# Filler matmuls in the tensor engine's opening schedule, placed between the layernorm, projection and row-spread steps

A Trainium2 kernel in raw Bass, reviewed for correctness before it was run.

## The reference

~~~python
import numpy as np
import jax
import jax.numpy as jnp
def _softmax(x, axis=-1):
    return jax.nn.softmax(x, axis=axis)
def _gelu(x):
    return jax.nn.gelu(x, approximate=True)
def _silu(x):
    return jax.nn.silu(x)
def _sigmoid(x):
    return jax.nn.sigmoid(x)
def _layernorm(x, axis=-1, eps=1e-05):
    m = jnp.mean(x, axis=axis, keepdims=True)
    v = jnp.var(x, axis=axis, keepdims=True)
    return (x - m) / jnp.sqrt(v + eps)
def _scatter_add(tgt, idx, src, axis=0):
    return tgt.at[idx].add(src)
def _segment_sum(src, seg, n):
    return jax.ops.segment_sum(src, seg, n)
kernel_name = 'mk_adj_preln_d1_adj_r2_d8f14c'
def setup_inputs(seed: int=0):
    np.random.seed(seed)
    _w = jnp.asarray
    def _rec_inputs():
        import jax
        import jax.numpy as jnp
        _gk = jax.random.key(seed)
        x = -0.0005207 + 1.001 * jax.random.normal(jax.random.fold_in(_gk, 1), (4096, 128), jnp.float32)
        _a = jax.random.bernoulli(jax.random.fold_in(_gk, 2), 0.000488281, (4096, 4096))
        _a = jnp.logical_or(_a, jnp.swapaxes(_a, -1, -2))
        _a = jnp.logical_or(_a, jnp.eye(4096, dtype=bool))
        adj = _a.astype(jnp.int32)
        return (x, adj)
    x, adj = _rec_inputs()
    def _L0_gnn_setup():
        import jax, jax.numpy as jnp
        import numpy as np
        N = 4096
        D_IN = 128
        D_OUT = 128
        NEG_INF = -9000000000000000.0
        key = jax.random.key(seed)
        k1, k2, k3, k4 = jax.random.split(key, 4)
        node_features = jax.random.normal(k1, (N, D_IN), dtype=jnp.float32)
        adjacency_matrix = jax.random.randint(k2, (N, N), 0, 2, dtype=jnp.int32)
        W = jax.random.normal(k3, (D_OUT, D_IN), dtype=jnp.float32) / np.sqrt(D_IN)
        b_W = jnp.zeros((D_OUT,), dtype=jnp.float32)
        a_vec = jax.random.normal(k4, (2 * D_OUT,), dtype=jnp.float32) / np.sqrt(2 * D_OUT)
        b_a = jnp.zeros((1,), dtype=jnp.float32)
        return {'node_features': node_features, 'adjacency_matrix': adjacency_matrix, 'W': W, 'b_W': b_W, 'a_vec': a_vec, 'b_a': b_a}
    _L0_gnn_all = _L0_gnn_setup()
    _L0_gnn_in = {k: v for k, v in _L0_gnn_all.items() if k in ('W', 'b_W', 'a_vec', 'b_a')}
    del _L0_gnn_all
    return {'x': x, 'adj': adj, 'L0_gnn_W': _L0_gnn_in['W'], 'L0_gnn_b_W': _L0_gnn_in['b_W'], 'L0_gnn_a_vec': _L0_gnn_in['a_vec'], 'L0_gnn_b_a': _L0_gnn_in['b_a']}
def reference(x, adj, L0_gnn_W, L0_gnn_b_W, L0_gnn_a_vec, L0_gnn_b_a):
    import jax
    import jax.numpy as jnp
    def _L0_gnn_ref(node_features, adjacency_matrix, W, b_W, a_vec, b_a):
        import jax, jax.numpy as jnp
        import numpy as np
        N = 4096
        D_IN = 128
        D_OUT = 128
        NEG_INF = -9000000000000000.0
        h = node_features @ W.T + b_W
        a1, a2 = (a_vec[:D_OUT], a_vec[D_OUT:])
        e = (h @ a1)[:, None] + (h @ a2)[None, :] + b_a[0]
        e = jnp.where(e > 0, e, 0.2 * e)
        scores = jnp.where(adjacency_matrix > 0, e, jnp.float32(NEG_INF))
        attention = jax.nn.softmax(scores, axis=1)
        h_prime = attention @ h
        return h_prime
    h = jnp.maximum(_layernorm(x, axis=-1), 0.0)
    x = x + _L0_gnn_ref(h, adj, L0_gnn_W, L0_gnn_b_W, L0_gnn_a_vec, L0_gnn_b_a)
    return x
_drawn_inputs = setup_inputs
def setup_inputs(seed=0):
    import zlib
    import numpy as np
    out = dict(_drawn_inputs(seed))
    spreads = {'L0_gnn_b_W': (0.0, 0.1)}
    factors = {}
    for name, (base, spread) in spreads.items():
        noise = np.random.default_rng([zlib.crc32(name.encode()), seed]).standard_normal(out[name].shape)
        drawn = base * np.exp(spread * noise) if base else spread * noise
        out[name] = jnp.asarray(drawn.astype(out[name].dtype))
    for name, factor in factors.items():
        out[name] = (out[name] * factor).astype(out[name].dtype)
    return out
~~~

## The kernel before

This version passed the check below.

Parts that the change does not touch are left out, as marked.

~~~python
import math
from contextlib import ExitStack
import concourse.bass as bass
from concourse import mybir
P = 128
ALU = mybir.AluOpType
ACT = mybir.ActivationFunctionType
F32 = mybir.dt.float32
I32 = mybir.dt.int32
BF16 = mybir.dt.bfloat16
F16 = mybir.dt.float16
AX_X = mybir.AxisListType.X
RMAX = bass.bass_isa.ReduceOp.max
LN_EPS = 1e-5
SLOPE = 0.2
NEG_INF = -9e15
SHIFT = 13 * math.log(2.0)
SHIFT_MAX = 1.9
SPREAD_MAX = 8.0
SLOPE_OUT = 1.0 - SLOPE
CEILING = 40000.0
FLOOR = 1.0
UPPER = 0xFFFFE000 - (1 << 32)
CONNECTED = 2.0 ** 120
_SETS = ((0, 4), (4, 8), (8, 16), (16, 24), (24, 32))
def gat_layer_kernel(nc, x_p, x_t, adj, adj_t, w_pack, b_W, out):
    DOUT, DIN = b_W.shape[0], x_t.shape[1]
    N = adj.shape[0]
    assert DIN == P and DOUT == P and N % P == 0
    NT = N // P
    NF = DOUT + 1
    S, T, H0, ONE, HC = 0, 1, 2, 2 + DOUT, 3 + DOUT
    WA, WT0, AV, BW, BA = DIN, DIN + 2, DIN + 2 + DOUT, DIN + 4 + DOUT, DIN + 5 + DOUT
    WIDE = DIN + 6 + DOUT
    CT = 4
    NCH = NT // CT
    GI = 8
    GC = GI * P
    NG = N // GC
    PAIRS = NT // 2
    NM = NG * PAIRS
    HELD = 5
    SLOTS = 4
    MASKS = 8
    EARLY = 1
    WARM = 8
    STEPS = 7
    INVERT_AT = 5
    SCALE_AT = 10
    ROWS_AT = (12, 14)
    REST_AT = HELD + MASKS
    STORE_AT = 6
    SETS = _SETS
    PARTS = ((0, GI), (GI, 2 * GI), (2 * GI, NT))
    FIRST_SETS = 2
    PIECES = ((0, 3), (3, 5), (5, 6), (6, 7), (7, 8))
    ENDS = 4
    STORES = NG - 1 + len(PIECES)
    X_BANK = (0, 3, 0, 3, 3, 3, 3, 3)
    H_BANK = (1, 4, 1, 4, 4, 4, 4, 4)
    G_BANK = 6
# ... lines 62 to 65 left out
    with ExitStack() as ctx:
        def sb(name, shape, dt):
            return ctx.enter_context(nc.sbuf_tensor(name, shape, dt))
        def sem(name):
            return ctx.enter_context(nc.semaphore(name))
# ... lines 71 to 74 left out
        V = sb("V", [P, NT, 2 * NF], F16)
        H = sb("H", [P, NT, HC], F32)
# ... lines 77 to 86 left out
        centre = sb("centre", [P, P], F32)
        ones = sb("ones", [P, P], F32)
        stats = sb("stats", [P, NT, 6], F32)
        mv = sb("mv", [P, NT, 2], F32)
# ... lines 91 to 115 left out
        ps = ctx.enter_context(nc.psum_tensor("ps", [P, 8, 512], F32))
        g_dram = nc.dram_tensor("g_dram", [N], F32, kind="Internal").ap()
        Z = xT[:].rearrange("p (g d) -> p g d", d=DIN)
        sums = ps[:, :, 0:3 * NF].rearrange("p b (a n) -> p b a n", a=3)
        w16 = w[:, :, :].rearrange("p a n -> p (a n)").bitcast(F16).rearrange("p (a n h) -> p a n h", a=SLOTS, h=2)
        pairs16 = pairs[:, :, :].rearrange("p a n -> p (a n)").bitcast(F16).rearrange("p (a n h) -> p a n h", a=2, h=2)
# ... lines 122 to 209 left out
        with nc.Block() as block:
# ... lines 211 to 270 left out
            def _(act):
                def relu_chunk(c):
                    act.wait_ge(centred, c + 1)
                    if c >= 2:
                        act.wait_ge(h_done, c - 1)
                    nc.scalar.activation(hT[:, (c % 2) * CT * P:(c % 2 + 1) * CT * P], ps[:, X_BANK[c], :],
                                         ACT.Relu).then_inc(relu_ready, 1)
                def take_chunk(c):
                    act.wait_ge(h_done, c + 1)
                    nc.scalar.activation(
                        H[:, c * CT:(c + 1) * CT, 0:2 + DOUT].rearrange("p (k a) n -> p k a n", k=2),
                        ps[:, H_BANK[c]:H_BANK[c] + 2, 0:2 * (2 + DOUT)].rearrange("p k (a n) -> p k a n", a=2),
                        ACT.Copy).then_inc(h_ready, 1)
                def roots_part():
# ... lines 285 to 327 left out
                act.wait_ge(wa_done, 1)
                nc.scalar.activation(wp[:, WA:WA + 2], ps[:, 5, 0:2], ACT.Copy).then_inc(wa_ready, 1)
                nc.scalar.activation(wsq[:], wp[:, WT0:WT0 + DOUT], ACT.Square,
                                     scale=(1.02 * DIN) ** 0.5).then_inc(squares_ready, 1)
# ... lines 332 to 367 left out
            def _(dve):
                step_ = chained(dve, dve_chain)
                g_ps = ps[:, G_BANK:G_BANK + 2, :].rearrange("p a n -> p (a n)")
                def weigh(m, side):
                    group, at = divmod(m, PAIRS)
# ... lines 373 to 516 left out
                dve.wait_ge(norm_summed, 1)
                nc.vector.tensor_reduce(norm[:], ps[:, 4, 0:DOUT], AX_X, ALU.max).then_inc(norm_ready, 1)
                statistics(1)
                dve.wait_ge(cc_done, 1)
                dve.wait_ge(wp_loaded, 16)
                step_(nc.vector.tensor_scalar(cc[:, 1:2], ps[:, 6, 0:1], wp[:, BA:BA + 1], None, ALU.add))
                step_(nc.vector.tensor_tensor(cc[:, 0:1], cc[:, 1:2], ps[:, 6, 1:2], ALU.add))
                nc.vector.tensor_scalar(cc[:, 1:2], cc[:, 0:1], -SLOPE_OUT, SHIFT, ALU.mult, ALU.add).then_inc(cc_ready, 1)
                dve.wait_ge(std_ready, 1)
                nc.vector.reciprocal(rstd[:, 1, 0:GI], rstd[:, 0, 0:GI]).then_inc(std_ready, 1)
                dve.wait_ge(root_ready, 1)
                step_(nc.vector.tensor_scalar(gg[:, 0:1], root[:], 1e-30, None, ALU.max))
                nc.vector.reciprocal(gg[:, 1:2], gg[:, 0:1]).then_inc(g_ready, 1)
                dve.wait_ge(g_ready, 1)
                dve.wait_ge(std_ready, 2)
                step_(nc.vector.tensor_scalar(rstd[:, 2, 0:GI], rstd[:, 1, 0:GI], gg[:, 1:2], None, ALU.mult))
                statistics(2, 0, 3)
                scores(0)
                dve.wait_ge(scores_ready, 1)
                nc.vector.tensor_reduce(tt[:, 0:1], st[:, 0:GI, T], AX_X, ALU.max).then_inc(t_limits, 1)
                statistics(2, 3, 5)
                dve.wait_ge(t_spread, 1)
                nc.vector.tensor_reduce(tx[:, 0:1], ps[:, G_BANK + 1, 0:P], AX_X, ALU.max).then_inc(t_bounds, 1)
                dve.wait_ge(t_bounds, 1)
                dve.wait_ge(cc_ready, 1)
                nc.vector.tensor_scalar(tt[:, 6:7], tx[:, 0:1], -SLOPE_OUT, cc[:, 1:2], ALU.mult, ALU.add)
                nc.vector.tensor_scalar(tt[:, 4:5], tx[:, 0:1], -SLOPE_OUT, SHIFT, ALU.mult, ALU.add)
                nc.vector.tensor_scalar(tt[:, 5:6], tx[:, 0:1], -SLOPE, SHIFT, ALU.mult, ALU.add).then_inc(shift_ready, 1)
                early_mask()
                pack(0)
                scale_weights(0)
                products(0)
                dve.wait_ge(pairs_ready, 1)
                weigh_first(0)
                lows(0)
                weigh_first(1)
                weigh(0, 1)
                statistics(2, 5, 8)
                weigh(1, 0)
                weigh(1, 1)
                products(1)
                lows(1)
                scores(1)
                weigh(2, 0)
                weigh(2, 1)
                pack(1)
                scale_weights(1)
                statistics(3)
                weigh(3, 0)
                weigh(3, 1)
                statistics(4)
                dve.wait_ge(pairs_ready, 2)
                weigh(4, 0)
                weigh(4, 1)
                weigh(5, 0)
                weigh(5, 1)
                weigh(6, 0)
                scores(2)
                weigh(6, 1)
                scale_weights(2)
                pack(2)
                weigh(7, 0)
                weigh(7, 1)
                dve.wait_ge(pairs_ready, 3)
                nc.vector.transpose(gT[:], pairs[:, 0, :]).then_inc(gT_ready, 1)
                for m in range(8, NM):
                    group, at = divmod(m, PAIRS)
                    past = group - 1
                    weigh(m, 0)
                    if past >= 0 and at == INVERT_AT:
                        inverse_sums(past)
                    weigh(m, 1)
                    if past == 0 and at == 3:
                        dve.wait_ge(scores_ready, 3)
                        nc.vector.tensor_reduce(tt[:, 2:3], st[:, :, T], AX_X, ALU.max)
                        nc.vector.tensor_reduce(tt[:, 3:4], st[:, :, T], AX_X, ALU.min, negate=True).then_inc(t_limits, 1)
                    if past >= 0 and at in ROWS_AT:
                        add_rows(past, ROWS_AT.index(at))
                for i in range(len(PIECES)):
                    if i == len(PIECES) - 1:
                        check_sums()
                        check_last()
                    inverse_last(i)
                    rows(i)
                dve.wait_ge(bad_ready, 5)
                nc.vector.tensor_scalar(flag[:], bad[:, NT + 4:NT + 5], 1.0, None, ALU.add).then_inc(flag_ready, 1)
            @block.gpsimd
            def _(pool):
                step = chained(pool, pool_chain)
                nc.gpsimd.memset(ones[:], 1.0).then_inc(ones_set, 1)
                nc.gpsimd.memset(zero_col[:], 0.0).then_inc(constants_ready, 1)
                nc.gpsimd.memset(ident[:], 0.0).then_inc(constants_ready, 1)
                nc.gpsimd.memset(eps_col[:], LN_EPS)
                nc.gpsimd.memset(powers[:], -0.5).then_inc(constants_ready, 1)
                def deviations(first, end):
                    r = slice(SETS[first][0], SETS[end - 1][1])
                    pool.wait_ge(stats_ready, end - FIRST_SETS)
                    nc.gpsimd.tensor_tensor(spread[:, 0, r], stats[:, r, 2], stats[:, r, 5], ALU.add)
                    step(nc.gpsimd.tensor_tensor(spread[:, 1, r], stats[:, r, 1], stats[:, r, 4], ALU.subtract))
                    step(nc.gpsimd.tensor_tensor(spread[:, 2, r], spread[:, 1, r], spread[:, 1, r], ALU.mult))
                    nc.gpsimd.tensor_scalar(spread[:, 0, r], spread[:, 0, r], 1.0 / DIN, LN_EPS, ALU.mult, ALU.add)
                    step(nc.gpsimd.tensor_scalar(spread[:, 2, r], spread[:, 2, r], 0.25, None, ALU.mult))
                    step(nc.gpsimd.tensor_tensor(spread[:, 3, r], spread[:, 0, r], spread[:, 2, r], ALU.add))
                    step(nc.gpsimd.tensor_tensor(rstd[:, 1, r], spread[:, 3, r], powers[:, 0:r.stop - r.start], ALU.pow))
                    pool.wait_ge(g_ready, 1)
                    nc.gpsimd.tensor_scalar(rstd[:, 2, r], rstd[:, 1, r], gg[:, 1:2], None, ALU.mult).then_inc(rstd_ready, 1)
                def add_b(i):
                    if i < FIRST_SETS:
                        pool.wait_ge(var_ready, i + 1)
                    else:
                        pool.wait_ge(stats_ready, i - FIRST_SETS + 1)
                    pool.wait_ge(b_row_loaded, 16)
                    for g in range(*SETS[i], 4):
                        ins = nc.gpsimd.tensor_tensor(x_sb[:, g:g + 4, :], x_sb[:, g:g + 4, :],
                                                      b_row[:].rearrange("p (a n) -> p a n", a=1).to_broadcast([P, 4, DIN]),
                                                      ALU.add)
                    ins.then_inc(xb_ready, 1)
                def halves(c, k0=0, k1=CT):
                    r = slice(c * CT + k0, c * CT + k1)
                    part = 1 if c < 4 else 2
                    pool.wait_ge(scaled_ready, part + 1)
                    pool.wait_ge(ones_ready, part + 1)
                    pool.wait_ge(h_ready, c + 1)
                    if c < 4:
                        pool.wait_ge(low_ready, c - 1)
                    by = evr[:, r].rearrange("p (n a) -> p n a", a=1).to_broadcast([P, k1 - k0, NF])
                    nc.gpsimd.tensor_tensor(V[:, r, 0:NF], H[:, r, H0:HC], by, ALU.mult)
                    step(nc.gpsimd.tensor_tensor(prod[:, c % 2, k0:k1, :], H[:, r, H0:HC], by, ALU.mult))
                    nc.gpsimd.tensor_tensor(V[:, r, NF:2 * NF], prod[:, c % 2, k0:k1, :], V[:, r, 0:NF],
                                            ALU.subtract).then_inc(v_ready, 1)
                deviations(2, 3)
                halves(2)
                halves(3)
                deviations(3, 5)
                halves(4, 0, 2)
                halves(4, 2, 4)
                for c in range(5, NCH):
                    halves(c)
                for i in range(len(SETS)):
                    add_b(i)
                pool.wait_ge(t_limits, 2)
                nc.gpsimd.partition_all_reduce(tx[:, 1:3], tt[:, 2:4], P, RMAX).then_inc(t_limits, 1)
                pool.wait_ge(t_limits, 3)
                step(nc.gpsimd.tensor_tensor(tt[:, 8:9], tx[:, 1:2], tx[:, 2:3], ALU.add))
                step(nc.gpsimd.tensor_tensor(tt[:, 9:10], tx[:, 1:2], tx[:, 0:1], ALU.subtract))
                nc.gpsimd.tensor_scalar(bad[:, NT:NT + 1], tt[:, 8:9], SPREAD_MAX, -1.0, ALU.is_le, ALU.mult)
                nc.gpsimd.tensor_scalar(bad[:, NT + 1:NT + 2], tt[:, 9:10], SHIFT_MAX, -1.0, ALU.is_le,
                                        ALU.mult).then_inc(gate_ready, 1)
                pool.wait_ge(bad_ready, 4)
                nc.gpsimd.partition_all_reduce(bad[:, NT + 4:NT + 5], bad[:, NT + 2:NT + 3], P,
                                               RMAX).then_inc(bad_ready, 1)
            @block.tensor
            def _(pe):
                def centre_chunk(c):
                    pe.wait_ge(xt_loaded[c], 16)
                    if c >= 2:
                        pe.wait_ge(relu_ready, c - 1 if c < 4 else c)
                    nc.tensor.matmul(ps[:, X_BANK[c], :], centre[:], xT[:, c * CT * P:(c + 1) * CT * P],
                                     start=True, stop=True).then_inc(centred, 1)
                def h_chunk(c):
                    pe.wait_ge(relu_ready, c + 1)
                    if c >= 2:
                        pe.wait_ge(h_ready, c - 1 if c < 4 else c)
                    for j in range(CT):
                        at = (j % 2) * (2 + DOUT)
                        tile = (c % 2) * CT + j
                        last = nc.tensor.matmul(ps[:, H_BANK[c] + j // 2, at:at + 2 + DOUT],
                                                hT[:, tile * P:(tile + 1) * P], wp[:, WA:WA + 2 + DOUT], start=(j % 2 == 0),
                                                stop=(j % 2 == 1), skip_group_check=True)
                    last.then_inc(h_done, 1)
                def products(m, k0, k1):
                    group, at = divmod(m, PAIRS)
                    if k0 == 0 and m < PAIRS:
                        if m < 4:
                            pe.wait_ge(low_ready, m // 2 + 1)
                        else:
                            pe.wait_ge(v_ready, m // 2 - 1 if m <= 8 else m // 2)
                    for side in range(2):
                        jt = 2 * at + side
                        if m == 0 and side == 0:
                            pe.wait_ge(w_begun, 1)
                        elif k0 == 0:
                            pe.wait_ge(w_ready, 2 * m + side + 1)
                        for k in range(k0, k1):
                            if m == 0 and side == 0 and k == CT:
                                pe.wait_ge(w_ready, 1)
                            col = side * GC + k * P
                            bank, a = sums_at(group, k)
                            nc.tensor.matmul(sums[:, bank, a, :], w16[:, m % SLOTS, col:col + P, 1], V[:, jt, 0:NF],
                                             start=(jt == 0 and a == 0), stop=False, skip_group_check=True)
                            nc.tensor.matmul(sums[:, bank, a, :], w16[:, m % SLOTS, col:col + P, 1], V[:, jt, NF:2 * NF],
                                             start=False, stop=False, skip_group_check=True)
                            last = nc.tensor.matmul(sums[:, bank, a, :], w16[:, m % SLOTS, col:col + P, 0], V[:, jt, 0:NF],
                                                    start=False, stop=(jt == NT - 1), skip_group_check=True)
                    return last
                def whole(m):
                    products(m, 0, GI).then_inc(mm_done, 1)
                pe.wait_ge(ones_set, 1)
                for _ in range(WARM):
                    nc.tensor.matmul(ps[:, 7, 0:P], ones[:], ones[:], start=True, stop=True)
                pe.wait_ge(wp_loaded, 16)
                nc.tensor.matmul(ps[:, 5, 0:2], wp[:, 0:DIN], wp[:, AV:AV + 2], start=True, stop=True).then_inc(wa_done, 1)
                nc.tensor.matmul(ps[:, 6, 0:2], wp[:, BW:BW + 1].to_broadcast([P, P]), wp[:, AV:AV + 2], start=True,
                                 stop=True).then_inc(cc_done, 1)
                pe.wait_ge(centre_ready, 1)
                centre_chunk(0)
                pe.wait_ge(squares_ready, 1)
                nc.tensor.matmul(ps[:, 4, 0:DOUT], ones[:], wsq[:], start=True, stop=True).then_inc(norm_summed, 1)
                centre_chunk(1)
                h_chunk(0)
                pe.wait_ge(norm_ready, 1)
                h_chunk(1)
                centre_chunk(2)
                pe.wait_ge(t_limits, 1)
                nc.tensor.transpose(ps[:, G_BANK + 1, 0:P], tt[:, 0:1].to_broadcast([P, P]), ident[:]).then_inc(t_spread, 1)
                centre_chunk(3)
                h_chunk(2)
                pe.wait_ge(t_bounds, 1)
                pe.wait_ge(pairs_ready, 1)
                for k in range(2):
                    for j in range(CT):
                        last = nc.tensor.transpose(ps[:, G_BANK + k, j * P:(j + 1) * P],
                                                   pairs[:, 0, k * CT + j:k * CT + j + 1].to_broadcast([P, P]), ident[:])
                    last.then_inc(rows_spread, 1)
                h_chunk(3)
                centre_chunk(4)
                pe.wait_ge(h_ready, 3)
                whole(0)
                h_chunk(4)
                centre_chunk(5)
                whole(1)
                h_chunk(5)
                centre_chunk(6)
                whole(2)
                h_chunk(6)
                centre_chunk(7)
                whole(3)
                h_chunk(7)
                for m in range(4, NM - ENDS):
                    if m == PAIRS:
                        pe.wait_ge(h_ready, NCH)
                    elif m == (NG - 1) * PAIRS:
                        pe.wait_ge(scaled_rows, 2 * (NG - 2))
                        pe.wait_ge(w_ready, 2 * PAIRS)
                    elif m % PAIRS == 0:
                        pe.wait_ge(scaled_rows, 2 * (m // PAIRS - 1))
                    whole(m)
                for i, (k0, k1) in enumerate(PIECES):
                    for m in range(NM - ENDS, NM):
                        ins = products(m, k0, k1)
                        if i == len(PIECES) - 1:
                            ins.then_inc(mm_done, 1)
                    if i < len(PIECES) - 1:
                        ins.then_inc(acc_done, 1)
        with nc.Block() as block:
            flat = adj_sb[:, :, :].rearrange("p a n -> p (a n)")
            conn = flat[:, 0:N]
            score = flat[:, N:2 * N].bitcast(F32)
            w_flat = w[:, :, :].rearrange("p a n -> p (a n)")
            keep = w_flat[:, 0:N]
            t_row = w_flat[:, N:2 * N]
            diag = centre
            pT = hT
            acc = ps[:, 4, 0:DOUT]
            def needed(eng):
                return eng.value_load(flag[0:1, 0:1], min_val=0, max_val=1)
            @block.sync
            def _(sp):
                sp.wait_ge(stored, 16 * STORES)
            @block.gpsimd
            def _(pool):
                with pool.If(needed(pool) > 0):
                    pool.wait_ge(stored, 16 * STORES)
                    with pool.Fori(0, NT) as g:
                        pool.dma_start(conn, adj_v[:, bass.ds(g, 1), :]).then_inc(gen_adj, 16)
                        pool.wait_ge(gen_rows, g + 1)
                        pool.dma_start(out_v[:, bass.ds(g, 1), :], Z[:, bass.ds(g, 1), :]).then_inc(gen_stored, 16)
                        pool.wait_ge(gen_stored, g * 16 + 16)
            @block.vector
            def _(dve):
                with dve.If(needed(dve) > 0):
                    for g in range(NT):
                        nc.vector.tensor_scalar(H[:, g, H0:ONE], H[:, g, H0:ONE], rstd[:, 1, g:g + 1], None,
                                                ALU.mult).then_inc(gen_h, 1)
                    for g in range(NT):
                        if g >= 1:
                            dve.wait_ge(gen_spread, g)
                        nc.vector.tensor_scalar(diag[:], ident[:], st[:, g, T:T + 1], None, ALU.mult).then_inc(gen_diag, 1)
                        dve.wait_ge(gen_spread, g + 1)
                        nc.vector.tensor_copy(t_row[:, g * P:(g + 1) * P], ps[:, 0, 0:P]).then_inc(gen_t, 1)
                    dve.wait_ge(gen_t, NT)
                    with dve.Fori(0, NT) as g:
                        g1 = bass.ds(g, 1)
                        done = [0]
                        def step(ins):
                            done[0] += 1
                            ins.then_inc(gen_dve, 1)
                            dve.wait_ge(gen_dve, g * STEPS + done[0])
                        dve.wait_ge(gen_adj, g * 16 + 16)
                        step(nc.vector.tensor_scalar(score, t_row, st[:, g1, S], cc[:, 0:1], ALU.add, ALU.add))
                        step(nc.vector.scalar_tensor_tensor(score, score, SLOPE, score, ALU.mult, ALU.max))
                        step(nc.vector.tensor_scalar(keep, conn, 0.0, None, ALU.is_gt))
                        step(nc.vector.tensor_tensor(score, score, keep, ALU.mult))
                        step(nc.vector.tensor_scalar(keep, keep, -1.0, -NEG_INF, ALU.add, ALU.mult))
                        step(nc.vector.tensor_tensor(score, score, keep, ALU.add))
                        nc.vector.tensor_reduce(tt[:, 7:8], score, AX_X, ALU.max, negate=True).then_inc(gen_scores, 1)
                        dve.wait_ge(gen_products, g * (NT // 4) + NT // 4)
                        step(nc.vector.reciprocal(rden[:, g1], den[:, g1]))
                        nc.vector.scalar_tensor_tensor(Z[:, g1, :], ps[:, 4:5, 0:DOUT], rden[:, g1],
                                                       x_sb[:, g1, :], ALU.mult, ALU.add).then_inc(gen_rows, 1)
                        assert done[0] == STEPS
            @block.scalar
            def _(act):
                with act.If(needed(act) > 0):
                    with act.Fori(0, NT) as g:
                        act.wait_ge(gen_scores, g + 1)
                        nc.scalar.activation(keep, score, ACT.Exp, bias=tt[:, 7:8],
                                             accum_out=den[:, bass.ds(g, 1)]).then_inc(gen_weights, 1)
                        for q in range(NT // 4):
                            act.wait_ge(gen_turned, g * (NT // 4) + q + 1)
                            nc.scalar.activation(pT[:, 0:512], ps[:, 0, :], ACT.Copy).then_inc(gen_copied, 1)
                            act.wait_ge(gen_products, g * (NT // 4) + q + 1)
            @block.tensor
            def _(pe):
                with pe.If(needed(pe) > 0):
                    pe.wait_ge(gen_h, NT)
                    for g in range(NT):
                        pe.wait_ge(gen_diag, g + 1)
                        if g >= 1:
                            pe.wait_ge(gen_t, g)
                        nc.tensor.matmul(ps[:, 0, 0:P], ones[:], diag[:], start=True, stop=True).then_inc(gen_spread, 1)
                    pe.wait_ge(gen_t, NT)
                    with pe.Fori(0, NT) as g:
                        pe.wait_ge(gen_weights, g + 1)
                        for q in range(NT // 4):
                            for j in range(4):
                                ins = nc.tensor.transpose(ps[:, 0, j * P:(j + 1) * P],
                                                          keep[:, (4 * q + j) * P:(4 * q + j + 1) * P], ident[:])
                            ins.then_inc(gen_turned, 1)
                            pe.wait_ge(gen_copied, g * (NT // 4) + q + 1)
                            for j in range(4):
                                jt = 4 * q + j
                                ins = nc.tensor.matmul(acc, pT[:, j * P:(j + 1) * P], H[:, jt, H0:ONE],
                                                       start=(jt == 0), stop=(jt == NT - 1))
                            ins.then_inc(gen_products, 1)
                        pe.wait_ge(gen_rows, g + 1)
_INS = ["x", "adj", "L0_gnn_W", "L0_gnn_b_W", "L0_gnn_b_a"]
def kernel(**inputs):
    import numpy as np
    import concourse.bacc as bacc
    from concourse.bass_utils import run_bass_kernel_spmd
    nc = bacc.Bacc("TRN2", target_bir_lowering=False, num_devices=1)
    arrays, aps = {}, {}
    for name in _INS:
        arrays[f"in_{name}"] = np.ascontiguousarray(inputs[name])
    arrays["in_adj_t"] = np.ascontiguousarray(np.asarray(inputs["adj"]).T)
    x = arrays["in_x"]
    arrays["in_x_t"] = np.ascontiguousarray(x.T.reshape(P, -1, 4 * P).transpose(1, 0, 2))
    tiles = x.reshape(-1, P, P)
    arrays["in_x_p"] = np.concatenate([tiles[a:b].transpose(1, 0, 2).ravel() for a, b in _SETS])
    W, b_W = arrays["in_L0_gnn_W"], arrays["in_L0_gnn_b_W"]
    a_pairs = np.asarray(inputs["L0_gnn_a_vec"]).reshape(2, -1).T
    b_a = np.broadcast_to(arrays["in_L0_gnn_b_a"], (P, 1))
    arrays["in_w_pack"] = np.ascontiguousarray(np.concatenate([W, np.zeros_like(a_pairs), W.T, a_pairs, b_W[:, None], b_a], 1))
    for name in ("in_x", "in_L0_gnn_W", "in_L0_gnn_b_a"):
        del arrays[name]
    for name, a in arrays.items():
        aps[name] = nc.dram_tensor(name, a.shape, mybir.dt.from_np(a.dtype), kind="ExternalInput").ap()
    out = nc.dram_tensor("out", np.asarray(inputs["x"]).shape, mybir.dt.float32, kind="ExternalOutput").ap()
    gat_layer_kernel(nc, aps["in_x_p"], aps["in_x_t"], aps["in_adj"], aps["in_adj_t"], aps["in_w_pack"],
                     aps["in_L0_gnn_b_W"], out)
    r = run_bass_kernel_spmd(nc, [arrays], core_ids=[0])
    return r.results[0]["out"]
~~~

## The change

The opening phase makes the tensor engine wait several times for the vector and scalar engines, and idle time lets its clock gate fall back to half rate. The change issues a few matmuls of `ones` by `ones` just before those waits, so the array stays busy until the main products begin. Their results are never used. They go to PSUM space taken to be free at that point: bank `G_BANK` before the row spread fills it, and the last 128 columns of bank 5 after that.

~~~diff
--- before.py
+++ after.py
@@ -713,8 +713,11 @@
                     products(m, 0, GI).then_inc(mm_done, 1)
                 pe.wait_ge(ones_set, 1)
                 for _ in range(WARM):
                     nc.tensor.matmul(ps[:, 7, 0:P], ones[:], ones[:], start=True, stop=True)
+                def idle_products(n):
+                    for _ in range(n):
+                        nc.tensor.matmul(ps[:, G_BANK, 0:P], ones[:], ones[:], start=True, stop=True)
                 pe.wait_ge(wp_loaded, 16)
                 nc.tensor.matmul(ps[:, 5, 0:2], wp[:, 0:DIN], wp[:, AV:AV + 2], start=True, stop=True).then_inc(wa_done, 1)
                 nc.tensor.matmul(ps[:, 6, 0:2], wp[:, BW:BW + 1].to_broadcast([P, P]), wp[:, AV:AV + 2], start=True,
                                  stop=True).then_inc(cc_done, 1)
@@ -723,15 +726,18 @@
                 pe.wait_ge(squares_ready, 1)
                 nc.tensor.matmul(ps[:, 4, 0:DOUT], ones[:], wsq[:], start=True, stop=True).then_inc(norm_summed, 1)
                 centre_chunk(1)
                 h_chunk(0)
+                idle_products(1)
                 pe.wait_ge(norm_ready, 1)
                 h_chunk(1)
                 centre_chunk(2)
+                idle_products(1)
                 pe.wait_ge(t_limits, 1)
                 nc.tensor.transpose(ps[:, G_BANK + 1, 0:P], tt[:, 0:1].to_broadcast([P, P]), ident[:]).then_inc(t_spread, 1)
                 centre_chunk(3)
                 h_chunk(2)
+                idle_products(1)
                 pe.wait_ge(t_bounds, 1)
                 pe.wait_ge(pairs_ready, 1)
                 for k in range(2):
                     for j in range(CT):
@@ -739,8 +745,10 @@
                                                    pairs[:, 0, k * CT + j:k * CT + j + 1].to_broadcast([P, P]), ident[:])
                     last.then_inc(rows_spread, 1)
                 h_chunk(3)
                 centre_chunk(4)
+                for _ in range(2):
+                    nc.tensor.matmul(ps[:, 5, 3 * P:4 * P], ones[:], ones[:], start=True, stop=True)
                 pe.wait_ge(h_ready, 3)
                 whole(0)
                 h_chunk(4)
                 centre_chunk(5)
~~~

## The check

The check is the build for the chip, then a run in the instruction-level simulator with its race detector on. The run must end, and the outputs must be finite and agree with the reference within bounds. The ways it can end:

A. it passes
B. a data race: two accesses to the same memory (SBUF, PSUM or DRAM) that nothing orders, a PSUM bank conflict among them
C. a semaphore race: a wait that different increments can meet, or an increment or clear that is not ordered with a wait and can change what the wait sees
D. deadlock or hang: instructions wait on each other for ever, whether the build finds the cycle, the simulator stops, or the run times out
E. NaN or inf turns up in an output or on the way
F. wrong values: finite, but they differ from the reference by more than the check allows
G. a read of memory that was never written or still holds another tile's data, or an access out of bounds
H. the build refuses the kernel: no space, an operand or instruction that the hardware rules do not allow, or a check of the builder such as low-precision accumulation
I. the chip stops the program with an error

## The review, before the run

The change adds no semaphore increments or waits, so all counts stay as in the passing version. The new risk is where five extra PSUM writes land, and when.

**Bank 6, first filler (least trusted).** `G_BANK` is 6. `idle_products` writes `ps[:, G_BANK, 0:P]`, which is columns 0 to 127 of bank 6. Columns 0 and 1 already hold live data: the matmul that signals `cc_done` writes `ps[:, 6, 0:2]`.

The vector engine reads those columns in `tensor_scalar(cc[:, 1:2], ps[:, 6, 0:1], ...)` and `tensor_tensor(cc[:, 0:1], cc[:, 1:2], ps[:, 6, 1:2], ALU.add)`. In its program order these follow the reduce that increments `norm_ready`, and then `statistics(1)`.

The first filler sits after `h_chunk(0)` and before `pe.wait_ge(norm_ready, 1)`. By then the tensor queue has waited on `ones_set`, `wp_loaded`, `centre_ready`, `squares_ready`, two `xt_loaded` semaphores and `relu_ready >= 1`. None of the visible producers of these follows the `cc` reads.

`relu_ready` comes from `relu_chunk(0)`, which itself waits only on `centred`. The scalar engine's call order is partly left out. An ordering would need it to wait for `cc_ready` or something later before the first Relu, and nothing in the Relu uses such a value. Even `norm_ready` would not help, because it is incremented before the reads.

So a write and two reads of the same PSUM bytes are unordered. If the filler lands first, both columns read 128, the sum over 128 ones. `cc[:, 0:1]` then becomes about 256 plus `b_a`, and the score offset is badly wrong. The race detector should object before any output comparison.

**Bank 6, second filler.** It follows `centre_chunk(2)` and precedes `pe.wait_ge(t_limits, 1)`. By now `norm_ready` has been waited for, but that still precedes the `cc` reads. The same race stands.

**Bank 6, third filler.** It comes after the `t_limits >= 1` wait. That increment follows the `cc` chain in the vector queue, so the reads are done. The concurrent `tx` reduce reads bank 7, a different bank. The row-spread transposes into bank 6 come later in the same tensor queue. Safe.

**Bank 5, columns 384 to 511.** The bytes are disjoint from `h_chunk(3)`, whose output in banks 4 and 5 ends at column 260. But `take_chunk(3)` reads `ps[:, H_BANK[c]:H_BANK[c] + 2, ...]`, that is banks 4 and 5, once `h_done` reaches 4.

The two fillers issue after `centre_chunk(4)`, which waits for `relu_ready >= 4`, and before `pe.wait_ge(h_ready, 3)`. Nothing there waits for `h_ready >= 4`; that wait is in `h_chunk(4)`, later. The PSUM page of the Trainium skill says a tensor-engine write and a scalar read in one bank and quadrant collide even at different columns. This is a second conflict, by bank.

**Accumulation bits.** `start=True` clears bits over the whole bank. In bank 5 all of `h_chunk(3)`'s accumulating writes are already issued in order, and the next user restarts. In bank 6 no accumulation is open. Safe.

**Reads.** `ones` is set by the pool engine and guarded by `pe.wait_ge(ones_set, 1)`. It is a 128 by 128 float32 tile, the same operand form as the WARM matmuls. Safe.

**Build.** 128 float32 columns fit one bank and the operands match existing uses.

**Deadlock.** The fillers carry no waits or increments. None.

**Numerics.** Results are discarded, so only the clobbered `cc` inputs matter.

Chances: A 3%, B 91%, C 0.5%, D 0.5%, E 0.5%, F 3%, G 0.5%, H 0.5%, I 0.5%.

Forecast: B.

## The result

The version failed with a data race.

~~~text
PsumBankConflict: PSUM bank conflict (core 0): DVE READ(ps) and the earlier PE WRITE(ps) both use PSUM bank 6, partitions 0-31, and nothing orders them: the earlier instruction is PE instruction #18 and engine DVE is only synchronized with PE instructions through #12. Two engines may not access one 2048-byte PSUM bank within the same 32-partition quadrant at the same time, reads included and whether or not their bytes overlap (here partitions 0-127 on PE and 0-127 on DVE): the bank is one single-ported RAM per partition and the hardware does not arbitrate. On trn2 the NEFF runs to completion and NRT reports TRAINIUM_NC_ERROR_TYPE_PSUM_COLLISION (NRT_EXEC_COMPLETED_WITH_ERR, code 1004), a colliding read can return corrupted data and a colliding Activation or DVE write is mostly dropped; measured for every pairing of a PE write, an Activation read or write and a DVE read or write in one block, clean across quadrants and across banks. Order the two with a semaphore wait, or put them on different banks. (neuron-cc's scheduler fences such pairs, in a pass concourse does not run; Tile serializes the accesses to each PSUM bank.)
Prior Instruction I-1157 :  PE Matmult out=[dt.float32@ps_set+3072:[[4096, 128], [1, 128]]] in=[dt.float32@ones_set:[[128, 128], [1, 128]], dt.float32@ones_set:[[128, 128], [1, 128]]] start_tensor_calc=True stop_tensor_calc=True tile_size=(128, 128) tile_position=(0, 0) 
Current Instruction I-549 : DVE TensorScalarPtr wait:S[wp_loaded]>=16 out=[dt.float32@cc_set+1:[[2, 128], [1, 1]]] in=[dt.float32@ps_set+3072:[[4096, 128], [1, 1]], dt.float32@wp_set+261:[[262, 128], [1, 1]]] op0=AluOpType.add reverse0=False op1=AluOpType.bypass reverse1=False apply_transpose=False is_tensor_scalar_addr=False is_scalar_tensor_tensor=False is_tensor_tensor_scan=False negate_second_output=False  update:S[dve_chain]++1
~~~

## The repair

A later version passed the same check. Against the failing version:

~~~diff
--- before.py
+++ after.py
@@ -708,53 +708,52 @@
                                              start=False, stop=False, skip_group_check=True)
                             last = nc.tensor.matmul(sums[:, bank, a, :], w16[:, m % SLOTS, col:col + P, 0], V[:, jt, 0:NF],
                                                     start=False, stop=(jt == NT - 1), skip_group_check=True)
                     return last
                 def whole(m):
                     products(m, 0, GI).then_inc(mm_done, 1)
                 pe.wait_ge(ones_set, 1)
                 for _ in range(WARM):
                     nc.tensor.matmul(ps[:, 7, 0:P], ones[:], ones[:], start=True, stop=True)
-                def idle_products(n):
+                def idle_products(bank, n):
                     for _ in range(n):
-                        nc.tensor.matmul(ps[:, G_BANK, 0:P], ones[:], ones[:], start=True, stop=True)
+                        nc.tensor.matmul(ps[:, bank, 0:P], ones[:], ones[:], start=True, stop=True)
                 pe.wait_ge(wp_loaded, 16)
                 nc.tensor.matmul(ps[:, 5, 0:2], wp[:, 0:DIN], wp[:, AV:AV + 2], start=True, stop=True).then_inc(wa_done, 1)
                 nc.tensor.matmul(ps[:, 6, 0:2], wp[:, BW:BW + 1].to_broadcast([P, P]), wp[:, AV:AV + 2], start=True,
                                  stop=True).then_inc(cc_done, 1)
                 pe.wait_ge(centre_ready, 1)
                 centre_chunk(0)
                 pe.wait_ge(squares_ready, 1)
                 nc.tensor.matmul(ps[:, 4, 0:DOUT], ones[:], wsq[:], start=True, stop=True).then_inc(norm_summed, 1)
                 centre_chunk(1)
                 h_chunk(0)
-                idle_products(1)
+                idle_products(G_BANK + 1, 1)
                 pe.wait_ge(norm_ready, 1)
                 h_chunk(1)
                 centre_chunk(2)
-                idle_products(1)
+                idle_products(G_BANK + 1, 1)
                 pe.wait_ge(t_limits, 1)
                 nc.tensor.transpose(ps[:, G_BANK + 1, 0:P], tt[:, 0:1].to_broadcast([P, P]), ident[:]).then_inc(t_spread, 1)
                 centre_chunk(3)
                 h_chunk(2)
-                idle_products(1)
                 pe.wait_ge(t_bounds, 1)
+                idle_products(G_BANK + 1, 1)
                 pe.wait_ge(pairs_ready, 1)
                 for k in range(2):
                     for j in range(CT):
                         last = nc.tensor.transpose(ps[:, G_BANK + k, j * P:(j + 1) * P],
                                                    pairs[:, 0, k * CT + j:k * CT + j + 1].to_broadcast([P, P]), ident[:])
                     last.then_inc(rows_spread, 1)
                 h_chunk(3)
                 centre_chunk(4)
-                for _ in range(2):
-                    nc.tensor.matmul(ps[:, 5, 3 * P:4 * P], ones[:], ones[:], start=True, stop=True)
                 pe.wait_ge(h_ready, 3)
+                idle_products(2, 2)
                 whole(0)
                 h_chunk(4)
                 centre_chunk(5)
                 whole(1)
                 h_chunk(5)
                 centre_chunk(6)
                 whole(2)
                 h_chunk(6)
                 centre_chunk(7)
~~~

## Which parts matter

Each of these was run through the same check:

- the repair without its part at lines 749 to 752 (from `for _ in range(2):`) of the failing version: failed with a data race ("PsumBankConflict: PSUM bank conflict (core 0): Activation READ(ps) and the earlier PE WRITE(ps) both use PSUM bank 5, partitions 0-31, and nothing orders them: the earlier instruction is PE instruction #46 and engine Activation is only synchronized with PE instructions through #43. Two engines may not access one 2048-byte PSUM bank within the same 32-partition quadrant at the same time, reads included and whether or not their bytes overlap (here partitions 0-127 on PE and 0-127 on Activation): the bank is one single-ported RAM per partition and the hardw")

## Why

**The fault.** `G_BANK` is 6, and nothing makes bank 6 free by the time the first filler runs. The matmul that signals `cc_done` leaves two live columns there, `ps[:, 6, 0:2]`. The vector engine reads them through `ps[:, 6, 0:1]` and `ps[:, 6, 1:2]`. The filler writes `ps[:, G_BANK, 0:P]`, columns 0 to 127 of the same bank, so it covers both columns.

**The count.** Counting tensor-engine matmuls and transposes from 1:

- the WARM matmuls are 1 to 8
- the `wa_done` matmul is 9
- the `cc_done` matmul is 10
- `centre_chunk(0)` is 11
- the `norm_summed` matmul is 12
- `centre_chunk(1)` is 13
- `h_chunk(0)` is 14 to 17
- the first `idle_products(1)` is 18

The message names PE instruction #18, and says that DVE is synchronized only through #12. That fits `dve.wait_ge(norm_summed, 1)`, the latest tensor-engine event the vector engine has waited for before the `cc` reads. `dve.wait_ge(cc_done, 1)` reaches only #10.

Nothing orders the pair in the other direction either. The filler stands before `pe.wait_ge(norm_ready, 1)`. Even that wait would not protect the reads, because the reduce that increments `norm_ready` precedes them in the vector queue. The printed instruction agrees: it reads `ps_set+3072`, which is 6 × 512 float32 columns, and adds the `BA` column of `wp` (261 = 128 + 5 + 128).

The second filler, before `pe.wait_ge(t_limits, 1)`, has the same defect as far as the printed code shows: `norm_ready` is still the latest vector event that the tensor queue waits for directly, and parts of the scalar engine's code that could add an order are left out. The run stopped at the first report, so this one was not run separately.

**The second conflict.** The run that keeps the bank 5 fillers fails on its own. Continuing the count in that version:

- `h_chunk(1)` is 19 to 22
- `centre_chunk(2)` is 23
- a filler is 24
- the `t_spread` transpose is 25
- `centre_chunk(3)` is 26
- `h_chunk(2)` is 27 to 30
- a filler is 31
- the eight row transposes are 32 to 39
- `h_chunk(3)` is 40 to 43
- `centre_chunk(4)` is 44
- the two bank 5 fillers are 45 and 46

The message names #46 against an Activation read synchronized through #43. That is `take_chunk(3)`, which waits for `h_done` and reads banks 4 and 5. Columns 384 to 511 are disjoint from its columns 0 to 259, but the bank is the same.

**The repair.** The first two fillers move to bank 7. Its visible vector reader at this stage is the `tx` reduce, which waits for `t_spread`. The transpose that signals it comes later in the tensor queue than both fillers, so the reduce is ordered after them. That cures the bank 6 race rather than hiding it. With this part in place and the bank 5 part left out, the reported failure is bank 5.

The bank 5 fillers become `idle_products(2, 2)` after `pe.wait_ge(h_ready, 3)`. `H_BANK[2]` is 1, so `take_chunk(2)` reads banks 1 and 2. The third `h_ready` marks that read as done, so bank 2 is free of it. The run without this part shows that the two fillers could not stay in bank 5 where they were.

The third filler in bank 6 was already ordered after the `cc` reads by the `t_limits` wait, so by reading it took no part in the failure. Its new place after `pe.wait_ge(t_bounds, 1)` follows from its new bank: earlier, it could meet the `tx` reduce in bank 7 (not run).

**Not settled.** No run shows what values the failing version would have produced, or whether the fillers keep the clock up or save time.

## On a chip

It could do harm on a chip, depending on when the two engines reach the bank. By the PSUM page of the Trainium skill, a tensor-engine write that overlaps a vector or scalar read in one bank and quadrant raises a collision, the run ends with status 1004 and the read can return wrong data. By the code, a first filler that finishes before the `cc` reads would also replace both columns with 128 and spoil the score offset without any collision; this was not run.

## The review in hindsight

The forecast was right, and the first place it named is the place the tool reported. The deciding step was to look up who already owned the filler's target: "Columns 0 and 1 already hold live data". It then walked every wait ahead of the filler, and saw that "Even `norm_ready` would not help, because it is incremented before the reads." The tool's synchronization through #12, the `norm_summed` matmul, agrees with that vector-queue order.

The bank 5 conflict was also called correctly, by bank and not by byte, with the right missing wait (`h_ready >= 4`). The partial-repair run confirms the conflict; no run adds that wait. The finding that the third filler is safe is not contradicted, though no run isolates it. No real flaw stands out.

## What to carry to other kernels

Work whose result is thrown away still writes memory, so a filler matmul needs the same check as a real one: list every read and write of its PSUM bank by another engine and find the wait that puts each one before or after the filler's write. Check by bank and quadrant, not by columns alone: the bank 5 fillers shared no column with the pending read and still failed. Of an engine's own work, a wait covers nothing that comes after the instruction carrying the matching increment, so compare the increment's place in that engine's queue with the place of the read. For each slot, check that the tensor queue has waited for the bank's earlier readers, that the bank's next reader waits for a later instruction in the same tensor queue, and that the bank holds no data still to be read and no open accumulation.
